# A change to a kernel

A Trainium2 kernel in raw Bass. Each change is traced through the code before it is run; then its result is given, and at the end why.

## The inputs

From the reference program:

~~~python
kernel_name = 'mk_flamingo_gated_d1_seqx_r8_c8f56e'
~~~

The reference program's inputs, by name, type and shape:

~~~text
x: float32 [4, 512, 128]
ctx_1024: float32 [4, 77, 128]
g_xattn: float32 [1]
g_ffn: float32 [1]
L0_xattn_Wq: float32 [128, 128]
L0_xattn_bq: float32 [128]
L0_xattn_Wk: float32 [128, 128]
L0_xattn_bk: float32 [128]
L0_xattn_Wv: float32 [128, 128]
L0_xattn_bv: float32 [128]
L0_xattn_Wo: float32 [128, 128]
L0_xattn_bo: float32 [128]
L0_ffn_Wqkv: float32 [6, 128, 3072]
L0_ffn_q_scale: float32 [6, 64]
L0_ffn_k_scale: float32 [6, 64]
L0_ffn_Wo: float32 [6, 1024, 128]
L0_ffn_ln_g: float32 [6, 128]
L0_ffn_ln_b: float32 [6, 128]
L0_ffn_W1: float32 [6, 128, 682]
L0_ffn_b1: float32 [6, 682]
L0_ffn_W2: float32 [6, 341, 128]
L0_ffn_b2: float32 [6, 128]
~~~

## The kernel

This version passes the check below. Parts that the changes do not touch are left out, as marked.

~~~python
from contextlib import ExitStack
import numpy as np
import concourse.bass as bass
from concourse import mybir
F32 = mybir.dt.float32
BF16 = mybir.dt.bfloat16
ALU = mybir.AluOpType
ACT = mybir.ActivationFunctionType
AX = mybir.AxisListType
P = 128
B, N, C = 4, 512, 128
CTX = 77
DEPTH, HEADS, DH, WIN = 6, 16, 64, 32
INNER = HEADS * DH
DFF = 341
TPG = N // P
GROUPS = DEPTH * B
HALVES = 2
UPG = TPG * HALVES
UNITS = GROUPS * UPG
HU = HEADS // HALVES
HP = HU // 2
UW = HU * DH
NW = P // WIN
BLK = [(0, 128), (128, 128), (256, DFF - 256)]
LN_EPS = 1e-5
NORM_MIN = 1e-12
LN_SHIFT = 2.0 ** 16
TURNS = ["y2", "shift_att", "y3", "shift_ffn", "y0", "ln_t", "gate0", "a1", "y1", "x_t"]
FIRST_TURNS = ["shift_att", "y0", "y1", "x_t"]
LAST_TURNS = ["y2", "y3", "shift_ffn", "ln_t", "gate0", "a1"]
def turn(g, name):
    if isinstance(g, int) and g == 0:
        return FIRST_TURNS.index(name) + 1
    lacking = len(TURNS) - len(FIRST_TURNS)
    order = LAST_TURNS if isinstance(g, int) and g == GROUPS else TURNS
    return len(TURNS) * g - lacking + order.index(name) + 1
# ... lines 38 to 45 left out
    scale = base[None, :] ** power[:, None]
# ... lines 47 to 65 left out
def build(nc, x_in, ctx_in, g_xattn, g_ffn, Wq, bq, Wk, bk, Wv, bv, Wo_x, bo, Wqkv, q_scale, k_scale,
          Wo, ln_g, ln_b, W1, b1, W2, b2, rope_in, mats_in, mask_in, out):
    ctx = ExitStack()
    with ctx:
        def sb(name, shape, dt=F32):
            return ctx.enter_context(nc.sbuf_tensor(name, shape, dt))
        def sem(name):
            return ctx.enter_context(nc.semaphore(name))
        ps = [ctx.enter_context(nc.psum_tensor(f"bank{i}", [P, 512], F32)) for i in range(8)]
        QKV_BANKS, QT_BANK, KT_BANK, SC_BANK, PT_BANK, PV_BANK, SHARED = ps[0:2], ps[2], ps[3], ps[4], ps[5], ps[6], ps[7]
# ... lines 76 to 87 left out
        b2r = sb("b2r", [P, DEPTH, C])
        cols = sb("cols", [P, DEPTH, 8])
        cur = sb("cur", [P, 8])
        x1 = sb("x1", [P, B * TPG, C])
        x = sb("x", [P, B * TPG, C])
        xa = sb("xa", [P, TPG, C])
        xsT = sb("xsT", [P, N])
        xf = sb("xf", [P, TPG, C])
        xn = sb("xn", [P, TPG, C])
        xnT = sb("xnT", [P, N])
# ... lines 98 to 107 left out
        ra = sb("ra", [P, 2 * UW])
        rb = sb("rb", [P, 2 * UW])
        qkn = sb("qkn", [P, 2, 2 * UW])
# ... lines 111 to 121 left out
        pr = sb("pr", [P, 2, UW])
# ... lines 123 to 125 left out
        mx = sb("mx", [P, HU])
# ... lines 127 to 129 left out
        def take(start, groups, width):
            return free[:, start:start + groups * width].rearrange("p (a c) -> p a c", c=width)
# ... lines 132 to 197 left out
        sq_done = sem("sq_done")
        cos_done = sem("cos_done")
        sin_done = sem("sin_done")
        ss_done = sem("ss_done")
        ssm_done = sem("ssm_done")
        ln_done = sem("ln_done")
        seed_done = sem("seed_done")
        newton_done = sem("newton_done")
        rn_done = sem("rn_done")
        rot_done = sem("rot_done")
        qn_done = sem("qn_done")
        kn_done = sem("kn_done")
        qT_mm = sem("qT_mm")
        kT_mm = sem("kT_mm")
        qT_ev = sem("qT_ev")
        kT_ev = sem("kT_ev")
        score_mm = sem("score_mm")
        max_done = sem("max_done")
        sub_done = sem("sub_done")
        exp_done = sem("exp_done")
        sum_done = sem("sum_done")
        rec_done = sem("rec_done")
        pT_mm = sem("pT_mm")
# ... lines 221 to 226 left out
        turn_mm = sem("turn_mm")
        turn_read = sem("turn_read")
        xa_low = sem("xa_low")
        xsT_ev = sem("xsT_ev")
        xf_low = sem("xf_low")
# ... lines 232 to 235 left out
        f_xn = sem("f_xn")
        b2_done = sem("b2_done")
        cur_done = sem("cur_done")
        xnT_done = sem("xnT_done")
# ... lines 240 to 250 left out
        def past(count):
            return max(count, 0) if isinstance(count, int) else count
        def ahead(count):
            return count + 1
        def settle(eng):
            eng.sem_inc(settled, 1)
        def alive(g, s, lag):
            if isinstance(g, int) and g == 0:
                return s >= lag
            if isinstance(g, int) and g == GROUPS:
                return s < lag
            return True
        def has_group(g, back):
            if isinstance(g, int) and g == 0:
                return back == 0
            if isinstance(g, int) and g == GROUPS:
                return back == 1
            return True
        def heads(ap, d=DH):
            return ap.rearrange("p (h d) -> p h d", d=d)
        def spread(ap, n):
            return ap.unsqueeze(2).to_broadcast([P, ap.shape[1], n])
        def vw_count(g, s):
            per_unit = 2 * (NW + 1)
            per_group = per_unit * TPG - 2
            return 16 * (per_group * g + per_unit * (s // HALVES + 1) - 2)
        block = ctx.enter_context(nc.Block())
        @block.sync
        def _(sp):
# ... lines 280 to 303 left out
            def second_weights(layer):
                sp.dma_start(w2[:, 0:2, :], W2[layer, 0:2 * P, :].rearrange("(i p) n -> p i n", p=P)).then_inc(w2_dma, 16)
                sp.dma_start(w2[0:DFF - 2 * P, 2, :], W2[layer, 2 * P:DFF, :]).then_inc(w2_dma, 16)
# ... lines 307 to 317 left out
            def v_copies(g, s):
                U = UPG * g + s
# ... lines 320 to 337 left out
            def next_weights(g):
                q = INNER * 3 // 4
                layer, part = (g // B + 1) % DEPTH, g % B
                place = (g // B + 1) % 2
                sp.dma_start(wqkv[:, place, bass.ds(part * q, q)], Wqkv[layer, :, bass.ds(part * q, q)]).then_inc(w_dma, 16)
                sp.dma_start(wo[:, place, bass.ds(2 * part, 2), :],
                             Wo[layer, bass.ds(2 * P * part, 2 * P), :].rearrange("(k p) n -> p k n", p=P)
                             ).then_inc(w_dma, 16)
            def body(g):
                for s in range(UPG):
                    v_copies(g, s)
                    if s == 4:
                        sp.wait_ge(qkv_mm, past(3 * UPG * g))
                        if has_group(g, 1):
                            sp.wait_ge(turn_mm, turn(g, "y3"))
                        settle(sp)
                        next_weights(g)
                if has_group(g, 1):
                    sp.wait_ge(a_mm, past(2 * g))
                    settle(sp)
                    sp.dma_start(w1[:, 0:2 * DFF], W1[g // B]).then_inc(w1_dma, 16)
                    sp.wait_ge(down_mm, past(g))
                    settle(sp)
                    second_weights(g // B)
# ... lines 362 to 370 left out
        def _(pe):
# ... lines 372 to 423 left out
            def shift(xg, inc):
                pe.matmul(SHARED[:, 0:TPG * 64], down1, xg(0, TPG), start=True, stop=True)
                pe.matmul(SHARED[:, 64:TPG * 64], wrap, xg(0, TPG - 1), start=False, stop=True,
                          skip_group_check=True).then_inc(inc, 1)
            def x_transposes(inc):
                for t in range(TPG):
                    mm = pe.transpose(SHARED[:, t * P:(t + 1) * P], xa[:, t, :], ident)
                mm.then_inc(inc, 1)
# ... lines 432 to 436 left out
            def take_turn(g, name):
                pe.wait_ge(turn_read, past(turn(g, name) - 1))
            def body(g):
                own, prev = has_group(g, 0), has_group(g, 1)
                for s in range(UPG):
                    U = UPG * g + s
# ... lines 443 to 554 left out
                    if prev and s == 6:
# ... lines 556 to 558 left out
                        take_turn(g, "gate0")
                        pe.matmul(SHARED[:, :], gate(0), xnT[:, :], start=True, stop=True).then_inc(turn_mm, 1)
                        if own:
                            pe.wait_ge(qT_ev, past(U))
                        else:
                            pe.wait_ge(oT_ev, UNITS)
                        pe.matmul(QT_BANK[:, :], gate(1), xnT[:, :], start=True, stop=True).then_inc(gate_mm, 1)
                        pe.wait_ge(pT_ev, past(U - 1 if own else UNITS))
                        pe.wait_ge(w1_pad, 1)
                        pe.matmul(PT_BANK[:, :], gate(2), xnT[:, :], start=True, stop=True).then_inc(gate_mm, 1)
                        pe.wait_ge(kT_ev, past(2 * U if own else 2 * UNITS))
                        pe.matmul(KT_BANK[:, :], w1[:, 0:P], xnT[:, :], start=True, stop=True).then_inc(a_mm, 1)
                    if own and s == 7:
                        take_turn(g, "x_t")
                        pe.wait_ge(xa_low, g + 1)
                        x_transposes(turn_mm)
                    if prev and s == 7:
                        if own:
                            pe.wait_ge(pT_ev, past(U - 1))
                        else:
                            pe.wait_ge(gate_read, past(2 * g))
                        pe.wait_ge(u_done, ahead(3 * g))
                        pe.wait_ge(w2_dma, past(32 * g))
                        for t_ in range(TPG):
# ... lines 583 to 591 left out
        def _(act):
            act.wait_ge(small_dma, 16 * 6)
            act.activation(tg[:, :], gcol[:, :], ACT.Tanh).then_inc(tanh_ready, 1)
            act.wait_ge(wxT_mm, 1)
            act.activation(wxT[:, :, :].rearrange("p a c -> p (a c)"), ps[0][:, :], ACT.Copy).then_inc(wxT_ev, 1)
            act.wait_ge(ctxT_mm, 1)
            act.activation(ctxT[:, :, :].rearrange("p b s -> p (b s)"), ps[1][:, 0:B * CTX], ACT.Copy).then_inc(ctxT_ev, 1)
            act.wait_ge(kx_mm, 1)
            act.activation(kxT[:, :, :].rearrange("p b s -> p (b s)"), ps[2][:, 0:B * CTX], ACT.Identity,
                           bias=bcol[:, 1:2]).then_inc(kx_ev, 1)
            act.wait_ge(vx_mm, 1)
            act.activation(vx[:, :, :].rearrange("p b c -> p (b c)"), ps[3][0:CTX, :], ACT.Copy).then_inc(vx_ev, 1)
            with act.Fori(0, B) as b:
                act.wait_ge(a_xnT, b + 1)
                act.activation(xnT[:, :], ps[0][:, :], ACT.Copy).then_inc(a_xnTev, 1)
                act.wait_ge(a_q, b + 1)
                act.activation(xsT[:, :], ps[1][:, :], ACT.Identity, bias=bcol[:, 0:1]).then_inc(a_qev, 1)
                act.wait_ge(a_sub, b + 1)
                act.activation(xf[:, :, 0:CTX], xf[:, :, 0:CTX], ACT.Exp, scale=float(C) ** -0.5).then_inc(a_exp, 1)
                act.wait_ge(a_pT, b + 1)
                act.activation(uT[0:CTX, 0, :], ps[3][0:CTX, :], ACT.Copy).then_inc(a_pTev, 1)
                act.wait_ge(a_rT, b + 1)
                act.activation(uT[:, 1, :], ps[5][:, :], ACT.Copy).then_inc(a_rTev, 1)
            act.wait_ge(b_x, ahead(B * TPG))
            act.activation(xa[:, :, 0:64], x[:, 0:TPG, 0:64], ACT.Copy).then_inc(p_low, 1)
            act.wait_ge(p_xT, 1)
            act.activation(xsT[:, :], SHARED[:, :], ACT.Copy).then_inc(xsT_ev, 1)
            act.wait_ge(zero_ready, 2)
            act.wait_ge(cst_ready, 5)
            act.preload_act_table_set("natural_log_exp_and_others")
            def estimate(U):
                act.wait_ge(ssm_done, past(U))
                act.wait_ge(newton_done, past(2 * (U - 1)))
                act.activation(lnn[:, :], ssm[:, :], ACT.Ln, scale=LN_SHIFT).then_inc(ln_done, 1)
                act.wait_ge(ln_done, past(U))
                act.wait_ge(rn_done, past(U - 1))
                act.activation(seed[:, :], lnn[:, :], ACT.Exp, bias=shift_back[:, 0:1], scale=-0.5).then_inc(seed_done, 1)
            def body(g):
                own, prev = has_group(g, 0), has_group(g, 1)
                for s in range(UPG):
                    U = UPG * g + s
                    if own:
                        act.wait_ge(sq_done, past(U - 1))
                        act.wait_ge(cos_done, past(2 * (U - 1)))
                        act.wait_ge(sin_done, past(2 * (U - 1)))
                        if s % 2 == 0 and alive(g, s, 1):
                            estimate(U)
                        act.wait_ge(qkv_mm, 3 * U + 1)
                        act.activation(qk[:, s % 2, 0:UW], QKV_BANKS[3 * s % 2][:, :], ACT.Copy).then_inc(qkv_ev, 1)
                    if alive(g, s, 1) and (s % 2 == 1 or not own):
                        estimate(U)
                    if own:
                        act.wait_ge(qkv_mm, 3 * U + 2)
                        act.activation(qk[:, s % 2, UW:], QKV_BANKS[(3 * s + 1) % 2][:, :], ACT.Copy).then_inc(qkv_ev, 1)
                    if alive(g, s, 2):
                        act.wait_ge(sub_done, past(U - 1))
                        act.wait_ge(pT_mm, past(U - 3))
                        act.wait_ge(sum_done, past(U - 3))
                        act.activation(pr[:, s % 2, :], pr[:, s % 2, :], ACT.Exp).then_inc(exp_done, 1)
                    if alive(g, s, 3):
                        so = (s - 3) % UPG
                        to, ho = so // HALVES, so % HALVES
                        act.wait_ge(oT_mm, past(U - 2))
                        if alive(g, s, 3 + 2 * HALVES + ho):
                            act.wait_ge(att_res, past(TPG * g + (s - 3) // HALVES - 1))
                        act.activation(oT[:, to % 2, HP * ho:HP * ho + HP, :].rearrange("p k q -> p (k q)"),
                                       QT_BANK[:, :], ACT.Copy).then_inc(oT_ev, 1)
                    if alive(g, s, 2):
                        act.wait_ge(pT_mm, past(U - 1))
                        act.wait_ge(pv_mm, past(U - 3))
                        act.activation(pT[:, s % 2].rearrange("p k q -> p (k q)"), PT_BANK[:, :],
                                       ACT.Copy).then_inc(pT_ev, 1)
                    if alive(g, s, 1):
                        sk = (s - 1) % UPG
                        tk, hk = sk // HALVES, sk % HALVES
                        act.wait_ge(qT_mm, past(U))
                        act.wait_ge(score_mm, past(U - 2))
                        act.activation(qT[:, sk % 2].rearrange("p k q -> p (k q)"), QT_BANK[:, :],
                                       ACT.Copy).then_inc(qT_ev, 1)
                    if alive(g, s, 1):
                        act.wait_ge(kT_mm, past(U))
                        act.wait_ge(score_mm, past(U - 6))
                        for h in range(2):
                            act.activation(kB[64 * h:64 * h + 64, HP * hk:HP * hk + HP, h, WIN + P * tk:WIN + P * tk + P],
                                           KT_BANK[64 * h:64 * h + 64, :].rearrange("p (k q) -> p k q", q=P),
                                           ACT.Copy).then_inc(kT_ev, 1)
                    if own:
                        act.wait_ge(qkv_ev, 3 * U + 2)
                        act.wait_ge(ss_done, past(U))
                        act.activation(sq[:, :], qk[:, s % 2, :], ACT.Square).then_inc(sq_done, 1)
                    if own:
                        act.wait_ge(qkv_mm, 3 * U + 3)
                        if alive(g, s, 2):
                            s2, g2 = (s - 2) % UPG, (g if s >= 2 else g - 1)
                            act.wait_ge(vw_dma[s2 % 2], vw_count(g2, s2))
                        act.activation(vs[:, s % 4], QKV_BANKS[(3 * s + 2) % 2][:, :].rearrange(
                            "p (k h d) -> p h k d", h=2, d=DH), ACT.Copy).then_inc(qkv_ev, 1)
                    if own and s == 3:
                        act.wait_ge(turn_mm, turn(g, "shift_att"))
                        b = (g + 1) % B
                        src = x[:, bass.ds(TPG * b, TPG), 0:64]
                        act.activation(xa[:, :, 0:64], src, ACT.Copy).then_inc(xa_low, 1)
                    if prev and s == 4:
                        act.wait_ge(att_res, past(TPG * g))
                        b = (g + B - 1) % B
                        src = x[:, bass.ds(TPG * b, TPG), 0:64]
                        act.activation(xf[:, :, 0:64], src, ACT.Copy).then_inc(xf_low, 1)
                    if prev and s == 5:
                        act.wait_ge(f_var, past(g))
                        act.activation(f_tmp[:, :], vare[:, :], ACT.Ln).then_inc(f_ln, 1)
                        act.wait_ge(f_ln, past(g))
                        act.activation(f_seed[:, :], f_tmp[:, :], ACT.Exp, scale=-0.5).then_inc(f_seeded, 1)
                    if prev and s == 6:
                        act.preload_act_table(ACT.Gelu)
                        act.wait_ge(cur_done, past(g))
                        act.wait_ge(turn_mm, turn(g, "gate0"))
                        act.activation(uT[:, 0, :], SHARED[:, :], ACT.Gelu, bias=cur[:, 5:6]).then_inc(turn_read, 1)
                        for i, bank in ((1, QT_BANK), (2, PT_BANK)):
                            m = BLK[i][1]
                            act.wait_ge(gate_mm, past(2 * g - 2 + i))
                            act.activation(uT[0:m, i, :], bank[0:m, :], ACT.Gelu,
                                           bias=cur[0:m, 5 + i:6 + i]).then_inc(gate_read, 1)
                        act.preload_act_table_set("natural_log_exp_and_others")
                    if own and s == 7:
                        act.wait_ge(turn_mm, turn(g, "x_t"))
                        act.wait_ge(qkv_mm, 3 * U + 3)
                        act.activation(xsT[:, :], SHARED[:, :], ACT.Copy).then_inc(turn_read, 1)
                        act.wait_ge(turn_read, turn(g, "x_t"))
                        act.sem_inc(xsT_ev, 1)
            body(0)
# ... lines 722 to 725 left out
        def _(dve):
# ... lines 727 to 736 left out
            with dve.Fori(0, B) as b:
                def normalise(src, dst, stat, rst, done):
# ... lines 739 to 747 left out
                    for t in range(TPG):
                        dve.tensor_scalar(dst(t), src(t), mv[:, t, 0:1], rstd[:, t:t + 1], ALU.subtract,
                                          ALU.mult).then_inc(done, 1)
                tile = lambda buf: (lambda t: buf[:, TPG * b + t, :])
                group = bass.ds(TPG * b, TPG)
                dve.wait_ge(b_x, ahead(TPG * b))
                normalise(tile(x1), lambda t: xn[:, t, :], a_stat, a_rstd, a_xn)
                dve.wait_ge(a_sc, b + 1)
                sc = heads(ps[2][:, :], P)[:, :, 0:CTX]
                dve.tensor_reduce(mx4[:, :], sc, AX.X, ALU.max).then_inc(a_mx, 1)
                dve.wait_ge(a_mx, b + 1)
                dve.tensor_tensor(xf[:, :, 0:CTX], sc, spread(mx4[:, :], CTX), ALU.subtract).then_inc(a_sub, 1)
                dve.wait_ge(a_exp, b + 1)
                dve.tensor_reduce(rs4[:, :], xf[:, :, 0:CTX], AX.X, ALU.add).then_inc(a_sum, 1)
                dve.wait_ge(a_sum, b + 1)
                dve.reciprocal(rr4[:, :], rs4[:, :]).then_inc(a_rec, 1)
                dve.wait_ge(a_rec, b + 1)
                dve.tensor_tensor(xf[:, :, 0:CTX], xf[:, :, 0:CTX], spread(rr4[:, :], CTX),
                                  ALU.mult).then_inc(a_pn, 1)
                dve.wait_ge(a_att, b + 1)
                dve.wait_ge(a_xn, 4 * b + 4)
                dve.tensor_tensor(xa[:, :, :], heads(ps[4][:, :], P), xn[:, :, :], ALU.add).then_inc(a_res, 1)
                dve.wait_ge(a_y, b + 1)
                dve.scalar_tensor_tensor(out=x1[:, group, :], in0=heads(ps[6][:, :], P), scalar=tg[:, 0:1],
                                         in1=x1[:, group, :], op0=ALU.mult, op1=ALU.add).then_inc(a_x1, 1)
                dve.wait_ge(a_x1, b + 1)
                normalise(tile(x1), tile(x), b_stat, b_rstd, b_x)
            dve.wait_ge(p_shift, 1)
            dve.tensor_copy(xa[:, :, 64:C], heads(SHARED[:, 0:TPG * 64])).then_inc(p_up, 1)
            def norms(g, s, U):
                dve.wait_ge(seed_done, past(U))
                dve.scalar_tensor_tensor(out=step[:, :], in0=seed[:, :], scalar=-0.5, in1=seed[:, :],
                                         op0=ALU.mult, op1=ALU.mult).then_inc(newton_done, 1)
                dve.wait_ge(newton_done, past(2 * U - 1))
                dve.tensor_tensor(step[:, :], step[:, :], ssm[:, :], ALU.mult).then_inc(newton_done, 1)
                dve.wait_ge(newton_done, past(2 * U))
                dve.wait_ge(kn_done, past(U - 1))
                dve.scalar_tensor_tensor(out=rn[:, :], in0=step[:, :], scalar=1.5, in1=seed[:, :],
                                         op0=ALU.add, op1=ALU.mult).then_inc(rn_done, 1)
                dve.wait_ge(rn_done, past(U))
                dve.wait_ge(rot_done, past(2 * U - 1))
                q = heads(qkn[:, (s - 1) % 2, 0:UW])
                dve.tensor_tensor(q, q, spread(rn[:, 0:HU], DH), ALU.mult).then_inc(qn_done, 1)
            def body(g):
                own, prev = has_group(g, 0), has_group(g, 1)
                for s in range(UPG):
                    U = UPG * g + s
                    if alive(g, s, 2):
                        if s % 2 == 0 and alive(g, s, 1):
                            norms(g, s, U)
                        dve.wait_ge(score_mm, past(U - 1))
                        dve.wait_ge(sub_done, past(U - 2))
                        dve.tensor_reduce(mx[:, :], heads(SC_BANK[:, :]), AX.X, ALU.max).then_inc(max_done, 1)
                        dve.wait_ge(max_done, past(U - 1))
                        dve.wait_ge(exp_done, past(U - 3))
                        dve.tensor_tensor(heads(pr[:, s % 2, :]), heads(SC_BANK[:, :]), spread(mx[:, :], DH),
                                          ALU.subtract).then_inc(sub_done, 1)
                    if alive(g, s, 1) and (s % 2 == 1 or not alive(g, s, 2)):
                        norms(g, s, U)
                    if prev and s == 7:
                        dve.wait_ge(a_mm, past(2 * g - 1))
                        dve.wait_ge(turn_read, turn(g, "gate0"))
                        dve.scalar_tensor_tensor(out=uT[:, 0, :], in0=KT_BANK[:, :], scalar=cur[:, 2:3],
                                                 in1=uT[:, 0, :], op0=ALU.add, op1=ALU.mult).then_inc(u_done, 1)
                    if own:
                        t = s // HALVES
                        if s == 0:
                            dve.wait_ge(table_ready, TPG + g)
                        dve.wait_ge(rot_done, past(2 * U))
                        for i in range(2):
                            dve.wait_ge(qkv_ev, 3 * U + i + 1)
                            table = tables[:, (g // B) % 2, t, 2 * DH * i:2 * DH * i + DH]
                            cut = slice(i * UW, (i + 1) * UW)
                            dve.tensor_tensor(heads(ra[:, cut]), heads(qk[:, s % 2, cut]),
                                              table.unsqueeze(1).to_broadcast([P, HU, DH]),
                                              ALU.mult).then_inc(cos_done, 1)
                    if own and s == 3:
                        dve.wait_ge(turn_mm, turn(g, "shift_att"))
                        dve.tensor_copy(xa[:, :, 64:C], heads(SHARED[:, 0:TPG * 64])).then_inc(turn_read, 1)
                    if prev and s == 5:
                        dve.wait_ge(f_xn, ahead(TPG * (g - 1)))
                        dve.wait_ge(turn_mm, turn(g, "shift_ffn"))
                        dve.tensor_copy(xf[:, :, 64:C], heads(SHARED[:, 0:TPG * 64])).then_inc(turn_read, 1)
                        dve.wait_ge(turn_read, turn(g, "shift_ffn"))
                        dve.wait_ge(xf_low, past(g))
                        settle(dve)
                        for t_ in range(TPG):
                            dve.bn_stats(stats[:, t_, :], xf[:, t_, :]).then_inc(f_stat, 1)
                        dve.wait_ge(f_stat, past(TPG * g))
                        settle(dve)
                        for t_ in range(TPG):
                            dve.bn_aggr(mv[:, t_, :], stats[:, t_, :]).then_inc(f_aggr, 1)
                        dve.wait_ge(f_aggr, past(TPG * g))
                        dve.tensor_scalar(vare[:, :], mv[:, :, 1], LN_EPS, None, ALU.add).then_inc(f_var, 1)
                    if prev and s == 6:
                        dve.wait_ge(f_seeded, past(g))
                        dve.scalar_tensor_tensor(out=f_tmp[:, :], in0=f_seed[:, :], scalar=-0.5, in1=f_seed[:, :],
                                                 op0=ALU.mult, op1=ALU.mult).then_inc(f_newton, 1)
                        dve.wait_ge(f_newton, past(2 * g - 1))
                        dve.tensor_tensor(f_tmp[:, :], f_tmp[:, :], vare[:, :], ALU.mult).then_inc(f_newton, 1)
                        dve.wait_ge(f_newton, past(2 * g))
                        dve.scalar_tensor_tensor(out=rstd[:, :], in0=f_tmp[:, :], scalar=1.5, in1=f_seed[:, :],
                                                 op0=ALU.add, op1=ALU.mult).then_inc(f_rstd, 1)
                        dve.wait_ge(f_rstd, ahead(g))
                        for t_ in range(TPG):
                            dve.tensor_scalar(xn[:, t_, :], xf[:, t_, :], mv[:, t_, 0:1], rstd[:, t_:t_ + 1],
                                              ALU.subtract, ALU.mult).then_inc(f_xn, 1)
                    if prev and s == 7:
                        dve.wait_ge(turn_mm, turn(g, "a1"))
                        dve.wait_ge(gate_read, past(2 * g - 1))
                        dve.scalar_tensor_tensor(out=uT[:, 1, :], in0=SHARED[:, :], scalar=cur[:, 3:4],
                                                 in1=uT[:, 1, :], op0=ALU.add, op1=ALU.mult).then_inc(turn_read, 1)
                        dve.wait_ge(turn_read, turn(g, "a1"))
                        dve.sem_inc(u_done, 1)
                    if alive(g, s, 2):
                        dve.wait_ge(rec_done, past(U - 2))
                        dve.wait_ge(exp_done, past(U - 1))
                        dve.tensor_reduce(rs[:, :], heads(pr[:, s % 2, :]), AX.X, ALU.add).then_inc(sum_done, 1)
                        dve.wait_ge(sum_done, past(U - 1))
                        dve.reciprocal(rr[:, s % 2, :], rs[:, :]).then_inc(rec_done, 1)
                    if own:
                        dve.wait_ge(sin_done, 2 * U + 1)
                        dve.wait_ge(cos_done, 2 * U + 1)
                        dve.wait_ge(kT_mm, past(U - 1))
                        dve.tensor_tensor(qkn[:, s % 2, 0:UW], ra[:, 0:UW], rb[:, 0:UW], ALU.add).then_inc(rot_done, 1)
                        dve.wait_ge(sin_done, 2 * U + 2)
                        dve.wait_ge(cos_done, 2 * U + 2)
                        dve.tensor_tensor(qkn[:, s % 2, UW:], ra[:, UW:], rb[:, UW:], ALU.add).then_inc(rot_done, 1)
                    if prev and s == 6:
                        dve.wait_ge(turn_mm, turn(g, "ln_t"))
                        dve.wait_ge(cur_done, past(g))
                        dve.tensor_scalar(xnT[:, :], SHARED[:, :], cur[:, 0:1], cur[:, 1:2], ALU.mult,
                                          ALU.add).then_inc(turn_read, 1)
                        dve.wait_ge(turn_read, turn(g, "ln_t"))
                        dve.sem_inc(xnT_done, 1)
                    if alive(g, s, 2):
                        dve.wait_ge(rec_done, past(U - 1))
                        dve.wait_ge(pv_mm, past(U - 1))
                        dve.wait_ge(oT_mm, past(U - 2))
                        dve.tensor_tensor(heads(o[:, :]), heads(PV_BANK[:, :]), spread(rr[:, s % 2, :], DH),
                                          ALU.mult).then_inc(o_done, 1)
                    if own:
                        dve.wait_ge(sq_done, U + 1)
                        dve.tensor_reduce(ss[:, :], heads(sq[:, :]), AX.X, ALU.add).then_inc(ss_done, 1)
                        dve.wait_ge(rn_done, past(U))
                        dve.wait_ge(ss_done, U + 1)
                        dve.tensor_scalar(ssm[:, :], ss[:, :], NORM_MIN ** 2, None, ALU.max).then_inc(ssm_done, 1)
                    if s % 2 == 1 and alive(g, s, 4):
                        tile = (s - 4) // 2 % TPG
                        gy = g if s >= 4 else g + B - 1
                        row = x[:, TPG * (gy % B) + tile, :]
                        dve.wait_ge(turn_mm, turn(g, f"y{tile}"))
                        dve.wait_ge(turn_read, past(turn(g, f"y{tile}") - 1))
                        dve.tensor_tensor(row, row, SHARED[:, 0:C], ALU.add).then_inc(turn_read, 1)
                        dve.wait_ge(turn_read, turn(g, f"y{tile}"))
                        dve.sem_inc(att_res, 1)
                    if prev and s == 7:
                        m = BLK[2][1]
                        dve.wait_ge(a_mm, past(2 * g))
                        dve.wait_ge(gate_read, past(2 * g))
                        dve.scalar_tensor_tensor(out=uT[0:m, 2, :], in0=KT_BANK[0:m, :], scalar=cur[0:m, 4:5],
                                                 in1=uT[0:m, 2, :], op0=ALU.add, op1=ALU.mult).then_inc(u_done, 1)
                        b = (g + B - 1) % B
                        rows = x[:, bass.ds(TPG * b, TPG), :]
                        dve.wait_ge(down_mm, past(g))
                        dve.wait_ge(b2_done, past(g))
                        dve.tensor_tensor(rows, rows, heads(PT_BANK[:, :], C), ALU.add).then_inc(down_read, 1)
            body(0)
            with dve.Fori(1, GROUPS) as g:
                body(g)
            body(GROUPS)
            dve.wait_ge(down_read, ahead(GROUPS))
            for b in range(B):
                rows = lambda buf: buf[:, TPG * b:TPG * (b + 1), :].rearrange("p t c -> p (t c)")
                dve.scalar_tensor_tensor(out=rows(x1), in0=rows(x), scalar=tg[:, 1:2], in1=rows(x1),
                                         op0=ALU.mult, op1=ALU.add).then_inc(fin, 1)
        @block.gpsimd
        def _(pool):
# ... lines 926 to 929 left out
            def inverse_root(b, stat, rst):
                pool.wait_ge(stat, 2 * TPG * b + 2 * TPG)
                settle(pool)
                pool.tensor_scalar(vare[:, :], mv[:, :, 1], LN_EPS, None, ALU.add).then_inc(rst, 1)
                pool.wait_ge(rst, 2 * b + 1)
                pool.tensor_tensor(rstd[:, :], vare[:, :], minus_half[:, 0:TPG], ALU.pow).then_inc(rst, 1)
            with pool.Fori(0, B) as b:
                inverse_root(b, a_stat, a_rstd)
                inverse_root(b, b_stat, b_rstd)
            pool.wait_ge(b_x, ahead(B * TPG))
            pool.memset(free, 0.0).then_inc(vw_zero, 1)
            pool.wait_ge(cst_dma, 16 * 9)
            for t in range(TPG):
                pool.tensor_tensor(tables[:, 0, t, :], rope[:, t, :], scales[:, 0, :], ALU.mult).then_inc(table_ready, 1)
            def body(g):
                own, prev = has_group(g, 0), has_group(g, 1)
                for s in range(UPG):
                    U = UPG * g + s
                    if own:
                        t = s // HALVES
                        if s == 0:
                            pool.wait_ge(table_ready, TPG + g)
                        for i in range(2):
                            pool.wait_ge(qkv_ev, 3 * U + i + 1)
                            pool.wait_ge(rot_done, past(2 * U))
                            settle(pool)
                            table = tables[:, (g // B) % 2, t, 2 * DH * i + DH:2 * DH * (i + 1)]
                            cut = slice(i * UW, (i + 1) * UW)
                            halves = lambda ap: ap.rearrange("p (h a d) -> p h a d", a=2, d=DH // 2)
                            pool.tensor_tensor(
                                halves(rb[:, cut]), halves(qk[:, s % 2, cut])[:, :, ::-1, :],
                                table.rearrange("p (a d) -> p a d", a=2).unsqueeze(1).to_broadcast([P, HU, 2, DH // 2]),
                                ALU.mult).then_inc(sin_done, 1)
                        pool.wait_ge(rot_done, 2 * U + 2)
                        pool.wait_ge(rn_done, U + 1)
                        settle(pool)
                        k = heads(qkn[:, s % 2, UW:])
                        pool.tensor_tensor(k, k, spread(rn[:, HU:], DH), ALU.mult).then_inc(kn_done, 1)
                    if prev and s == 4:
                        if isinstance(g, int):
                            pool.wait_ge(cols_dma, 16 * 9)
                        pool.wait_ge(u_done, ahead(3 * (g - 1)))
                        pool.tensor_copy(cur[:, :], cols[:, (g - 1) // B, :]).then_inc(cur_done, 1)
                        pool.wait_ge(turn_mm, turn(g, "shift_ffn"))
                        pool.wait_ge(xf_low, past(g))
                        settle(pool)
                        b = (g + B - 1) % B
                        rows = x[:, bass.ds(TPG * b, TPG), :]
                        pool.tensor_tensor(rows, rows, b2r[:, (g - 1) // B, :].unsqueeze(1).to_broadcast([P, TPG, C]),
                                           ALU.add).then_inc(b2_done, 1)
                    if own and s == 7:
                        layer, place, part = (g // B + 1) % DEPTH, (g // B + 1) % 2, g % B
                        pool.wait_ge(cos_done, past(2 * UPG * g))
                        settle(pool)
                        pool.tensor_tensor(tables[:, place, part, :], rope[:, part, :], scales[:, layer, :],
                                           ALU.mult).then_inc(table_ready, 1)
            pool.wait_ge(cols_dma, 16 * 9)
            body(0)
            with pool.Fori(1, GROUPS) as g:
                body(g)
            body(GROUPS)
_INS = ["x", "ctx_1024", "g_xattn", "g_ffn", "L0_xattn_Wq", "L0_xattn_bq", "L0_xattn_Wk", "L0_xattn_bk", "L0_xattn_Wv",
        "L0_xattn_bv", "L0_xattn_Wo", "L0_xattn_bo", "L0_ffn_Wqkv", "L0_ffn_q_scale", "L0_ffn_k_scale", "L0_ffn_Wo",
        "L0_ffn_ln_g", "L0_ffn_ln_b", "L0_ffn_W1", "L0_ffn_b1", "L0_ffn_W2", "L0_ffn_b2"]
def kernel(**inputs):
# ... lines 995 to 1002 left out
    for name, a in given:
        arrays[f"in_{name}_dram"] = a
        args.append(nc.dram_tensor(f"in_{name}_dram", a.shape, _mybir.dt.from_np(a.dtype), kind="ExternalInput").ap())
    out = nc.dram_tensor("out_0_dram", (B, N, C), _mybir.dt.float32, kind="ExternalOutput").ap()
# ... lines 1007 to 1010 left out
~~~

## The check

Each version is built for the chip and then run in the instruction-level simulator with its race detector on. The run must end, and the outputs must be finite and agree with the reference within bounds. A version can fail by a data race, a semaphore race, a deadlock, NaN or inf, wrong values, a read of memory that it has not written, or a refusal by the build. The simulator fills memory that was never written with NaN and refuses most reads of bytes that still belong to an earlier tile. The race detector takes semaphore waits and drains, with what follows from them, as order. Queue order serves between TensorE's matmuls and transposes, except in the row-tile case below; on another engine it does not order a compute instruction's write after an earlier compute instruction's read, whatever the distance. It also counts as data races, when nothing orders them, two engines on one PSUM bank and 32-partition quadrant, reads included; two matmuls from different row tiles of one tiling mode into one bank and quadrant; and two Pool instructions in which different Q7 cores both read or both write the same 16 partitions, the cores being counted from each operand's start partition. A wait on an engine's compute instruction covers its earlier compute instructions. Most reads of SBUF or PSUM bytes last written under another tensor's name are refused, padding included.

## Change 1, to the kernel above

~~~diff
--- before.py
+++ after.py
@@ -204,7 +204,8 @@
         seed_done = sem("seed_done")
         newton_done = sem("newton_done")
         rn_done = sem("rn_done")
-        rot_done = sem("rot_done")
+        rotq_done = sem("rotq_done")
+        rotk_done = sem("rotk_done")
         qn_done = sem("qn_done")
         kn_done = sem("kn_done")
         qT_mm = sem("qT_mm")
@@ -619,6 +620,13 @@
             act.wait_ge(zero_ready, 2)
             act.wait_ge(cst_ready, 5)
             act.preload_act_table_set("natural_log_exp_and_others")
+            def exponentials(g, s):
+                U = UPG * g + s
+                if alive(g, s, 2):
+                    act.wait_ge(sub_done, past(U - 1))
+                    act.wait_ge(pT_mm, past(U - 3))
+                    act.wait_ge(sum_done, past(U - 3))
+                    act.activation(pr[:, s % 2, :], pr[:, s % 2, :], ACT.Exp).then_inc(exp_done, 1)
             def estimate(U):
                 act.wait_ge(ssm_done, past(U))
                 act.wait_ge(newton_done, past(2 * (U - 1)))
@@ -631,6 +639,8 @@
                 for s in range(UPG):
                     U = UPG * g + s
                     if own:
+                        if s == 0:
+                            exponentials(g, s)
                         act.wait_ge(sq_done, past(U - 1))
                         act.wait_ge(cos_done, past(2 * (U - 1)))
                         act.wait_ge(sin_done, past(2 * (U - 1)))
@@ -643,11 +653,15 @@
                     if own:
                         act.wait_ge(qkv_mm, 3 * U + 2)
                         act.activation(qk[:, s % 2, UW:], QKV_BANKS[(3 * s + 1) % 2][:, :], ACT.Copy).then_inc(qkv_ev, 1)
-                    if alive(g, s, 2):
-                        act.wait_ge(sub_done, past(U - 1))
-                        act.wait_ge(pT_mm, past(U - 3))
-                        act.wait_ge(sum_done, past(U - 3))
-                        act.activation(pr[:, s % 2, :], pr[:, s % 2, :], ACT.Exp).then_inc(exp_done, 1)
+                    if s > 0 or not own:
+                        exponentials(g, s)
+                    if own and s == 3:
+                        act.wait_ge(turn_mm, turn(g, "shift_att"))
+                        act.activation(xa[:, :, 64:C], heads(SHARED[:, 0:TPG * 64]), ACT.Copy).then_inc(turn_read, 1)
+                    if prev and s == 5:
+                        act.wait_ge(f_xn, ahead(TPG * (g - 1)))
+                        act.wait_ge(turn_mm, turn(g, "shift_ffn"))
+                        act.activation(xf[:, :, 64:C], heads(SHARED[:, 0:TPG * 64]), ACT.Copy).then_inc(turn_read, 1)
                     if alive(g, s, 3):
                         so = (s - 3) % UPG
                         to, ho = so // HALVES, so % HALVES
@@ -675,6 +689,13 @@
                             act.activation(kB[64 * h:64 * h + 64, HP * hk:HP * hk + HP, h, WIN + P * tk:WIN + P * tk + P],
                                            KT_BANK[64 * h:64 * h + 64, :].rearrange("p (k q) -> p k q", q=P),
                                            ACT.Copy).then_inc(kT_ev, 1)
+                    if prev and s == 6:
+                        act.wait_ge(turn_mm, turn(g, "ln_t"))
+                        act.wait_ge(cur_done, past(g))
+                        act.activation(xnT[:, :], SHARED[:, :], ACT.Identity, bias=cur[:, 1:2],
+                                       scale=cur[:, 0:1]).then_inc(turn_read, 1)
+                        act.wait_ge(turn_read, turn(g, "ln_t"))
+                        act.sem_inc(xnT_done, 1)
                     if own:
                         act.wait_ge(qkv_ev, 3 * U + 2)
                         act.wait_ge(ss_done, past(U))
@@ -785,25 +806,29 @@
                 dve.scalar_tensor_tensor(out=rn[:, :], in0=step[:, :], scalar=1.5, in1=seed[:, :],
                                          op0=ALU.add, op1=ALU.mult).then_inc(rn_done, 1)
                 dve.wait_ge(rn_done, past(U))
-                dve.wait_ge(rot_done, past(2 * U - 1))
+                dve.wait_ge(rotq_done, past(U))
                 q = heads(qkn[:, (s - 1) % 2, 0:UW])
                 dve.tensor_tensor(q, q, spread(rn[:, 0:HU], DH), ALU.mult).then_inc(qn_done, 1)
+            def head(g, s):
+                U = UPG * g + s
+                if s % 2 == 0 and alive(g, s, 1):
+                    norms(g, s, U)
+                if alive(g, s, 2):
+                    dve.wait_ge(score_mm, past(U - 1))
+                    dve.wait_ge(sub_done, past(U - 2))
+                    dve.tensor_reduce(mx[:, :], heads(SC_BANK[:, :]), AX.X, ALU.max).then_inc(max_done, 1)
+                    dve.wait_ge(max_done, past(U - 1))
+                    dve.wait_ge(exp_done, past(U - 3))
+                    dve.tensor_tensor(heads(pr[:, s % 2, :]), heads(SC_BANK[:, :]), spread(mx[:, :], DH),
+                                      ALU.subtract).then_inc(sub_done, 1)
+                if s % 2 == 1 and alive(g, s, 1):
+                    norms(g, s, U)
             def body(g):
                 own, prev = has_group(g, 0), has_group(g, 1)
                 for s in range(UPG):
                     U = UPG * g + s
-                    if alive(g, s, 2):
-                        if s % 2 == 0 and alive(g, s, 1):
-                            norms(g, s, U)
-                        dve.wait_ge(score_mm, past(U - 1))
-                        dve.wait_ge(sub_done, past(U - 2))
-                        dve.tensor_reduce(mx[:, :], heads(SC_BANK[:, :]), AX.X, ALU.max).then_inc(max_done, 1)
-                        dve.wait_ge(max_done, past(U - 1))
-                        dve.wait_ge(exp_done, past(U - 3))
-                        dve.tensor_tensor(heads(pr[:, s % 2, :]), heads(SC_BANK[:, :]), spread(mx[:, :], DH),
-                                          ALU.subtract).then_inc(sub_done, 1)
-                    if alive(g, s, 1) and (s % 2 == 1 or not alive(g, s, 2)):
-                        norms(g, s, U)
+                    if s > 0:
+                        head(g, s)
                     if prev and s == 7:
                         dve.wait_ge(a_mm, past(2 * g - 1))
                         dve.wait_ge(turn_read, turn(g, "gate0"))
@@ -813,7 +838,8 @@
                         t = s // HALVES
                         if s == 0:
                             dve.wait_ge(table_ready, TPG + g)
-                        dve.wait_ge(rot_done, past(2 * U))
+                        dve.wait_ge(rotq_done, past(U))
+                        dve.wait_ge(rotk_done, past(U))
                         for i in range(2):
                             dve.wait_ge(qkv_ev, 3 * U + i + 1)
                             table = tables[:, (g // B) % 2, t, 2 * DH * i:2 * DH * i + DH]
@@ -821,13 +847,8 @@
                             dve.tensor_tensor(heads(ra[:, cut]), heads(qk[:, s % 2, cut]),
                                               table.unsqueeze(1).to_broadcast([P, HU, DH]),
                                               ALU.mult).then_inc(cos_done, 1)
-                    if own and s == 3:
-                        dve.wait_ge(turn_mm, turn(g, "shift_att"))
-                        dve.tensor_copy(xa[:, :, 64:C], heads(SHARED[:, 0:TPG * 64])).then_inc(turn_read, 1)
                     if prev and s == 5:
                         dve.wait_ge(f_xn, ahead(TPG * (g - 1)))
-                        dve.wait_ge(turn_mm, turn(g, "shift_ffn"))
-                        dve.tensor_copy(xf[:, :, 64:C], heads(SHARED[:, 0:TPG * 64])).then_inc(turn_read, 1)
                         dve.wait_ge(turn_read, turn(g, "shift_ffn"))
                         dve.wait_ge(xf_low, past(g))
                         settle(dve)
@@ -869,17 +890,7 @@
                         dve.wait_ge(sin_done, 2 * U + 1)
                         dve.wait_ge(cos_done, 2 * U + 1)
                         dve.wait_ge(kT_mm, past(U - 1))
-                        dve.tensor_tensor(qkn[:, s % 2, 0:UW], ra[:, 0:UW], rb[:, 0:UW], ALU.add).then_inc(rot_done, 1)
-                        dve.wait_ge(sin_done, 2 * U + 2)
-                        dve.wait_ge(cos_done, 2 * U + 2)
-                        dve.tensor_tensor(qkn[:, s % 2, UW:], ra[:, UW:], rb[:, UW:], ALU.add).then_inc(rot_done, 1)
-                    if prev and s == 6:
-                        dve.wait_ge(turn_mm, turn(g, "ln_t"))
-                        dve.wait_ge(cur_done, past(g))
-                        dve.tensor_scalar(xnT[:, :], SHARED[:, :], cur[:, 0:1], cur[:, 1:2], ALU.mult,
-                                          ALU.add).then_inc(turn_read, 1)
-                        dve.wait_ge(turn_read, turn(g, "ln_t"))
-                        dve.sem_inc(xnT_done, 1)
+                        dve.tensor_tensor(qkn[:, s % 2, 0:UW], ra[:, 0:UW], rb[:, 0:UW], ALU.add).then_inc(rotq_done, 1)
                     if alive(g, s, 2):
                         dve.wait_ge(rec_done, past(U - 1))
                         dve.wait_ge(pv_mm, past(U - 1))
@@ -907,6 +918,9 @@
                         dve.wait_ge(gate_read, past(2 * g))
                         dve.scalar_tensor_tensor(out=uT[0:m, 2, :], in0=KT_BANK[0:m, :], scalar=cur[0:m, 4:5],
                                                  in1=uT[0:m, 2, :], op0=ALU.add, op1=ALU.mult).then_inc(u_done, 1)
+                    if own and s == 7:
+                        head(g + 1, 0)
+                    if prev and s == 7:
                         b = (g + B - 1) % B
                         rows = x[:, bass.ds(TPG * b, TPG), :]
                         dve.wait_ge(down_mm, past(g))
@@ -941,6 +955,14 @@
             pool.wait_ge(cst_dma, 16 * 9)
             for t in range(TPG):
                 pool.tensor_tensor(tables[:, 0, t, :], rope[:, t, :], scales[:, 0, :], ALU.mult).then_inc(table_ready, 1)
+            def add_b2(g):
+                pool.wait_ge(turn_mm, turn(g, "shift_ffn"))
+                pool.wait_ge(xf_low, past(g))
+                settle(pool)
+                b = (g + B - 1) % B
+                rows = x[:, bass.ds(TPG * b, TPG), :]
+                pool.tensor_tensor(rows, rows, b2r[:, (g - 1) // B, :].unsqueeze(1).to_broadcast([P, TPG, C]),
+                                   ALU.add).then_inc(b2_done, 1)
             def body(g):
                 own, prev = has_group(g, 0), has_group(g, 1)
                 for s in range(UPG):
@@ -951,7 +973,8 @@
                             pool.wait_ge(table_ready, TPG + g)
                         for i in range(2):
                             pool.wait_ge(qkv_ev, 3 * U + i + 1)
-                            pool.wait_ge(rot_done, past(2 * U))
+                            pool.wait_ge(rotq_done, past(U))
+                            pool.wait_ge(rotk_done, past(U))
                             settle(pool)
                             table = tables[:, (g // B) % 2, t, 2 * DH * i + DH:2 * DH * (i + 1)]
                             cut = slice(i * UW, (i + 1) * UW)
@@ -960,7 +983,14 @@
                                 halves(rb[:, cut]), halves(qk[:, s % 2, cut])[:, :, ::-1, :],
                                 table.rearrange("p (a d) -> p a d", a=2).unsqueeze(1).to_broadcast([P, HU, 2, DH // 2]),
                                 ALU.mult).then_inc(sin_done, 1)
-                        pool.wait_ge(rot_done, 2 * U + 2)
+                        pool.wait_ge(cos_done, 2 * U + 2)
+                        pool.wait_ge(sin_done, 2 * U + 2)
+                        pool.wait_ge(kT_mm, past(U - 1))
+                        settle(pool)
+                        pool.tensor_tensor(qkn[:, s % 2, UW:], ra[:, UW:], rb[:, UW:], ALU.add).then_inc(rotk_done, 1)
+                        if prev and s == 5:
+                            add_b2(g)
+                        pool.wait_ge(rotk_done, U + 1)
                         pool.wait_ge(rn_done, U + 1)
                         settle(pool)
                         k = heads(qkn[:, s % 2, UW:])
@@ -970,13 +1000,8 @@
                             pool.wait_ge(cols_dma, 16 * 9)
                         pool.wait_ge(u_done, ahead(3 * (g - 1)))
                         pool.tensor_copy(cur[:, :], cols[:, (g - 1) // B, :]).then_inc(cur_done, 1)
-                        pool.wait_ge(turn_mm, turn(g, "shift_ffn"))
-                        pool.wait_ge(xf_low, past(g))
-                        settle(pool)
-                        b = (g + B - 1) % B
-                        rows = x[:, bass.ds(TPG * b, TPG), :]
-                        pool.tensor_tensor(rows, rows, b2r[:, (g - 1) // B, :].unsqueeze(1).to_broadcast([P, TPG, C]),
-                                           ALU.add).then_inc(b2_done, 1)
+                    if prev and not own and s == 5:
+                        add_b2(g)
                     if own and s == 7:
                         layer, place, part = (g // B + 1) % DEPTH, (g // B + 1) % 2, g % B
                         pool.wait_ge(cos_done, past(2 * UPG * g))
~~~

### Trace

1. The hunks, in order.
 - Semaphores: `rot_done` becomes `rotq_done` and `rotk_done`.
 - ScalarE: `exponentials(g, s)` wraps the Exp on `pr` with its three waits. It is called first at `s == 0` of an own group, elsewhere at the old place.
 - ScalarE gains three SHARED reads: to `xa` upper (s 3), `xf` upper (s 5) and `xnT` (s 6, `xnT_done`).
 - VectorE: `norms` waits on `rotq_done`. `head(g, s)` wraps norms, the max and the subtract; body calls it for `s > 0`, and `head(g + 1, 0)` runs at the end of s 7. The cos products wait on both rot semaphores.
 - VectorE loses the two shift copies, the k rotation add and the `xnT` affine.
 - GpSimd: gains the k rotation add (`qkn` upper half, `rotk_done`); `add_b2` moves from s 4 to s 5.

2. Semaphore counts. `rotq_done` and `rotk_done` each rise once per unit, to U+1 at unit U. The old wait `rot_done >= 2U` meant both adds of unit U-1; the new pair at `past(U)` says the same. `norms` needed the q add of unit U-1, formerly `2U - 1`; `rotq_done >= U` is that. These counts agree, and each semaphore has one incrementing engine.

3. The k add on GpSimd, unit U. It reads `ra` (VectorE), closed by `cos_done >= 2U+2`. It reads `rb` (GpSimd, same partitions), closed by `sin_done >= 2U+2`. It overwrites `qkn[:, s % 2, UW:]`, last used by unit U-2; `kT_mm >= U-1` is the same wait that the q add keeps. The next `ra` and `rb` writers wait on both rot semaphores. All operands are SBUF, legal for GpSimd. The later `k` scaling waits `rotk_done >= U+1`. This holds.

4. ScalarE's `xa` copy at s 3 of group 0. Is the bank free and the destination unread? `act.wait_ge(turn_mm, turn(g, "shift_att"))` is `turn_mm >= 1`. The prologue's PE read of `xa` is covered by ScalarE's own `act.wait_ge(p_xT, 1)`. SHARED `[:, 0:256]` seen as 4 by 64 matches `xa[:, :, 64:C]`. The next turn on PE waits `turn_read`, so the bank is not rewritten under the read. The x_t turn comes after the y turns, so it sees this copy too. Closed for group 0.

5. The `xf` and `xnT` reads run with `prev`, so from group 1. Each waits for its `turn_mm`; the `xf` copy keeps `f_xn >= 4(g-1)+1` with VectorE; the `xnT` operation keeps `cur_done`, and `scale=cur[:, 0:1], bias=cur[:, 1:2]` are per-partition operands that ScalarE may take. VectorE still waits `turn_read` for shift_ffn before bn_stats. `add_b2` keeps `turn_mm`, `xf_low` and its settle. Nothing opens here on the printed lines.

6. The order of VectorE's head. For even s, `head` runs `norms` first and the max and subtract after it. `norms(g, s, U)` begins `dve.wait_ge(seed_done, past(U))`. The call `head(g + 1, 0)` in body(0) has g = 1, s = 0, U = 8. `alive(1, 0, 1)` and `alive(1, 0, 2)` are both True, so `norms` waits `seed_done >= 8` before the subtract is issued.

7. Who raises `seed_done` to 8? Only `estimate`, called at every unit from U = 1 (at U = 0, `alive(0, 0, 1)` is False). Each call adds one, so `estimate(U)` brings it to U. Units 1 to 7 give 7; the eighth is `estimate(8)`, at s 0 of group 1.

8. Where does ScalarE reach `estimate(8)`? In body(1), s = 0, the order under `own` is now `exponentials(g, s)`, the waits on `sq_done`, `cos_done`, `sin_done`, and only then `if s % 2 == 0 and alive(g, s, 1): estimate(U)`. ScalarE issues in program order, and a wait in its stream holds all that follows.

9. What does that early `exponentials` wait for? With U = 8: `act.wait_ge(sub_done, past(U - 1))`, so `sub_done >= 7`. Its only increment is the subtract in `head`, run for units with lag 2. Units 2, 3, 4, 5, 6, 7 give 1 to 6. The seventh is the subtract of unit 8, in `head(1, 0)`, behind `norms(1, 0, 8)`.

10. Can either wait be met another way? A trip through s 2 of group 0 shows the contrast: ScalarE runs `estimate(2)` before any Exp, so `seed_done` reaches 2, VectorE does norms then the subtract, and `exponentials(0, 2)` gets `sub_done >= 1`. At s 4 and s 6 the same holds. At odd s, `head` does the subtract before `norms`, and ScalarE there needs the subtract before or after as it pleases: `estimate` at odd s precedes the Exp and needs only `ssm_done`. Only s 0 has norms before the subtract on VectorE and the Exp before the estimate on ScalarE.

11. So at U = 8: ScalarE holds at `sub_done >= 7` (value 6); VectorE holds at `seed_done >= 8` (value 7). `ssm_done >= 8` was already raised by unit 7 before `head(1, 0)`. Each engine waits for an instruction behind the other's wait. GpSimd then also stops at unit 7 on `rn_done >= 8`. The skill's page on debugging hangs names an unsatisfiable set of semaphore waits as a usual cause of a hang.

12. Is the left-out part able to break it? The omitted ScalarE lines after `body(0)` drive the remaining groups; the loop shown in full on VectorE and GpSimd runs g from 1. For any such call, symbolic or integer, `own` and `alive` are True at s 0, so the order stands. The left-out PE lines raise neither `sub_done` nor `seed_done` as printed uses show.

13. Could another fault be met first? Group 0 runs steps 3 and 4's new accesses only, and both are ordered. Operand shapes and memories raise no refusal. The certain failure is the circular wait at the start of group 1, met on every schedule; the forecast is a deadlock between ScalarE and VectorE.

Verdict before the run: it deadlocks (chance of passing: 3 in 100).

### Result

The version deadlocked.

~~~text
DeadlockException: Deadlock detected!
simulate(): machine quiescent with 7 timeline(s) still parked — deadlock:
  Core 0: ACT waits for DVE, DVE waits for ACT.
  The program has branches, so an instruction said to be still to come may never run.
  Core 0: ACT is stuck at I-2476 (RegisterAlu, just before kernel.py:629): sub_done (Sem174) is 6 and must be >= 7. DVE I-3468 (TensorTensor, kernel.py:822) would add 1, but comes 9 instructions after I-3454, where DVE is stuck; 9 more instructions would add to it.
  Core 0: DVE is stuck at I-3454 (TensorScalarPtr, kernel.py:800): seed_done (Sem161) is 7 and must be >= 8. ACT I-2490 (Activation, kernel.py:636) would add 1, but comes 8 instructions after I-2476, where ACT is stuck; 8 more instructions would add to it.
  Core 0: PE is stuck at I-4832 (FusedRegOps, just before kernel.py:453): qkv_ev (Sem154) is 24 and must be >= 25. ACT I-2496 (Activation, kernel.py:650) would add 1, but comes 10 instructions after I-2476, where ACT is stuck; 23 more instructions would add to it.
  Core 0: PL is stuck at I-4390 (EventSemaphore, just before kernel.py:997): rn_done (Sem163) is 7 and must be >= 8. DVE I-3459 (TensorScalarPtr, kernel.py:806) would add 1, but comes 3 instructions after I-3454, where DVE is stuck; 8 more instructions would add to it.
  Core 0: SP is stuck at I-213 (EventSemaphore, just before kernel.py:334): qkv_ev (Sem154) is 24 and must be >= 27. ACT I-2496 (Activation, kernel.py:650) would add 1, but comes 10 instructions after I-2476, where ACT is stuck; 23 more instructions would add to it.
~~~

## Trying a fix

Step 11 found it: ACT at `sub_done` 6 of 7, DVE at `seed_done` 7 of 8. The early Exp is the fault; its old place restores `estimate(8)` first. PE's halt at `qkv_ev` 24 of 25 makes Exp before the q copy doubtful, whichever order VectorE takes.

~~~diff
--- before.py
+++ after.py
@@ -640,6 +640,4 @@
                     U = UPG * g + s
                     if own:
-                        if s == 0:
-                            exponentials(g, s)
                         act.wait_ge(sq_done, past(U - 1))
                         act.wait_ge(cos_done, past(2 * (U - 1)))
@@ -654,6 +652,5 @@
                         act.wait_ge(qkv_mm, 3 * U + 2)
                         act.activation(qk[:, s % 2, UW:], QKV_BANKS[(3 * s + 1) % 2][:, :], ACT.Copy).then_inc(qkv_ev, 1)
-                    if s > 0 or not own:
-                        exponentials(g, s)
+                    exponentials(g, s)
                     if own and s == 3:
                         act.wait_ge(turn_mm, turn(g, "shift_att"))
~~~

`estimate(8)` now needs only waits met by unit 7, so `norms`, the subtract and the Exp follow in turn, with the q and k copies already issued. No count changes. The early VectorE head, the GpSimd add and the ScalarE reads remain. Risk lies in later groups: `shift_ffn`, `ln_t` and the head placed before `down_read` have not yet run, and their PE order is left out. A pass is likely. Chance of passing: 77 in 100.

The patched version passed the check.

The pass confirms that with the Exp at its old place the cycle is gone and the later groups complete; nothing was run on a chip. It cures the fault but gives up the early Exp, a part of the change. Its doubt about an Exp before the q copy guesses at left-out PE lines. Another order would keep it: `estimate(U)` ahead of the early `exponentials(g, s)`. It removes the cycle above, but whether PE raises `score_mm` to 7 before its wait for `qkv_ev` 25 depends on left-out lines.

## Why change 1 failed

The rule comes from the code: a wait holds what follows it in its engine's stream, so two engines halt when each waits for an instruction behind the other's wait. Before the change, `estimate(U)` preceded the Exp within each unit, so `norms` ahead of the subtract on VectorE was harmless. A chip would hang too, since the Trainium skill's hang page names an unsatisfiable set of semaphore waits as a cause.

The trace in hindsight. The forecast of a deadlock was right. Steps 8 to 11 decided it, and their counts match the message.

Step 10 is false in "needs only `ssm_done`": `estimate` also waits `newton_done` at 2(U-1) and `rn_done` at U-1, both raised by the preceding unit's `norms`, so its conclusion stands. Step 1 is false in "runs at the end of s 7": in own groups from g = 1, the `down_mm` wait and the `rows` add follow it on VectorE.

Step 12 is false in "For any such call": at g = GROUPS `own` is False, which leaves the halt in group 1 as it is. Step 4 on `p_xT` and step 12 rest partly on left-out lines. The result confirms that ScalarE ends group 0 and that ScalarE and VectorE halt before any group 1 turn (GpSimd is still in unit 7). By itself it says nothing of step 5, but the patched version keeps the accesses of that step and passed.

To carry over. When a change moves an instruction with its waits ahead of another on the same engine, check whether a wait moved up depends, through another engine's program order, on the instruction it has overtaken, and run the counts at the first point where the new order takes effect, here a loop boundary.
